# A change to a kernel

A Trainium2 kernel in raw Bass. Each change is traced through the code before it is run; then its result is given, and at the end why.

## The reference

~~~python
import numpy as np
import jax
import jax.numpy as jnp
def _softmax(x, axis=-1):
    return jax.nn.softmax(x, axis=axis)
def _gelu(x):
    return jax.nn.gelu(x, approximate=True)
def _silu(x):
    return jax.nn.silu(x)
def _sigmoid(x):
    return jax.nn.sigmoid(x)
def _layernorm(x, axis=-1, eps=1e-05):
    m = jnp.mean(x, axis=axis, keepdims=True)
    v = jnp.var(x, axis=axis, keepdims=True)
    return (x - m) / jnp.sqrt(v + eps)
def _scatter_add(tgt, idx, src, axis=0):
    return tgt.at[idx].add(src)
def _segment_sum(src, seg, n):
    return jax.ops.segment_sum(src, seg, n)
kernel_name = 'mk_adj_resnorm_d1_adj_r2_64b2d9'
def setup_inputs(seed: int=0):
    np.random.seed(seed)
    _w = jnp.asarray
    def _rec_inputs():
        import jax
        import jax.numpy as jnp
        _gk = jax.random.key(seed)
        x = -0.0002928 + 1 * jax.random.normal(jax.random.fold_in(_gk, 1), (8192, 256), jnp.float32)
        _a = jax.random.bernoulli(jax.random.fold_in(_gk, 2), 0.000244141, (8192, 8192))
        _a = jnp.logical_or(_a, jnp.eye(8192, dtype=bool))
        _af = _a.astype(jnp.float32)
        _af = _af * jax.random.uniform(jax.random.fold_in(_gk, 3), (8192, 8192), jnp.float32, 0.05, 1)
        adj = _af
        return (x, adj)
    x, adj = _rec_inputs()
    def _L0_gnn_setup():
        import jax, jax.numpy as jnp
        import numpy as np
        def _bin_sign(v):
            return jnp.sign(v)
        def _bin_sign_z(v):
            return jnp.maximum(jnp.sign(v), 0.0)
        key = jax.random.key(seed)
        k1, k2, k3 = jax.random.split(key, 3)
        N, D_IN, D_OUT = (4096, 256, 256)
        x = jax.random.normal(k1, (N, D_IN), dtype=jnp.float32)
        support = jax.random.uniform(k2, (N, N), dtype=jnp.float32)
        weight = jax.random.normal(k3, (D_OUT, D_IN), dtype=jnp.float32)
        return {'x': x, 'support': support, 'weight': weight}
    _L0_gnn_all = _L0_gnn_setup()
    _L0_gnn_in = {k: v for k, v in _L0_gnn_all.items() if k in ('weight',)}
    del _L0_gnn_all
    return {'x': x, 'adj': adj, 'L0_gnn_weight': _L0_gnn_in['weight']}
def reference(x, adj, L0_gnn_weight):
    import jax
    import jax.numpy as jnp
    def _L0_gnn_ref(x, support, weight):
        import jax, jax.numpy as jnp
        import numpy as np
        def _bin_sign(v):
            return jnp.sign(v)
        def _bin_sign_z(v):
            return jnp.maximum(jnp.sign(v), 0.0)
        bw = _bin_sign(weight)
        ba = _bin_sign_z(x)
        xw = ba @ bw.T
        out = support @ xw
        return jax.nn.relu(out)
    x = _layernorm(x + _L0_gnn_ref(x, adj, L0_gnn_weight), axis=-1)
    return x
_drawn_inputs = setup_inputs
def setup_inputs(seed=0):
    import zlib
    import numpy as np
    out = dict(_drawn_inputs(seed))
    spreads = {}
    factors = {}
    for name, (base, spread) in spreads.items():
        noise = np.random.default_rng([zlib.crc32(name.encode()), seed]).standard_normal(out[name].shape)
        drawn = base * np.exp(spread * noise) if base else spread * noise
        out[name] = jnp.asarray(drawn.astype(out[name].dtype))
    for name, factor in factors.items():
        out[name] = (out[name] * factor).astype(out[name].dtype)
    return out
~~~

## The kernel

This version passes the check below. Lines that stand in the diff are not repeated here, as marked.

~~~python
import concourse.bass as bass
from concourse import mybir
from contextlib import ExitStack
P = 128
Q = 32
G = P // Q
BANK = 512
def build(nc, x, adj, w, out):
    f32, f32r, bf16 = mybir.dt.float32, mybir.dt.float32r, mybir.dt.bfloat16
    ALU = mybir.AluOpType
    ACT = mybir.ActivationFunctionType
    N, D = x.shape
    MB = BANK
# ... lines 14 to 66 stand in the diff
        def sb(name, shape, dt):
            return ctx.enter_context(nc.sbuf_tensor(name, shape, dt))
        def sem(name):
            return ctx.enter_context(nc.semaphore(name))
        with nc.sbuf_tensor("x_sb", [P, CH * KB, D], f32) as x_sb:
            pass
        xw = sb("xw", [P, CH * KB, D], f32r)
        raw = sb("raw", [P, SLOTS, NT * KG], f32)
        turned = sb("turned", [P, TP, UE], f32)
        hi = sb("hi", [P, RING, UE], f32r)
        lo = sb("lo", [P, RING, UE], f32r)
        rows = sb("rows", [P, MT, D], f32)
        relu = sb("relu", [P, DH, MB], f32)
        ident = sb("ident", [P, P], f32)
        ident_b = sb("ident_b", [P, P], bf16)
        stats = sb("stats", [P, MT, 6], f32)
        mv = sb("mv", [P, MT, 2], f32)
        std = sb("std", [P, MT], f32)
        rstd = sb("rstd", [P, MT], f32)
        shift = sb("shift", [P, MT], f32)
        eps = sb("eps", [P, 1], f32)
        flat = [t.rearrange("p a b -> p (a b)") for t in (relu[:], rows[:])]
        step_x = flat[0].bitcast(bf16).rearrange("p (s k d) -> p s k d", s=STEP_BUFS, k=GK)
        step_xT = flat[1].bitcast(bf16).rearrange("p (s k a n) -> p s k a n", s=2, k=GK, a=DH)
        w_sb, w_neg = (flat[1][:, i * DH * D:(i + 1) * DH * D].rearrange("p (a i) -> p a i", a=DH) for i in range(2))
        sign_w = sb("sign_w", [P, DH, D], bf16)
        sign_wT = sb("sign_wT", [P, DH, D], bf16)
        ps = ctx.enter_context(nc.psum_tensor("ps", [P, 8 * BANK], f32))
# ... lines 95 to 108 stand in the diff
        zeroed = sem("zeroed")
        idents_made = sem("idents_made")
        w_negs = sem("w_negs")
        signs_made = sem("signs_made")
        signs_turned = sem("signs_turned")
# ... lines 114 to 121 stand in the diff
        his_made = sem("his_made")
        p_los_made = sem("p_los_made")
        v_los_made = sem("v_los_made")
        units_used = sem("units_used")
        first_halves = sem("first_halves")
        relus_made = sem("relus_made")
        relus_turned = sem("relus_turned")
        sums_made = sem("sums_made")
        stats_made = sem("stats_made")
        mvs_made = sem("mvs_made")
        stds_made = sem("stds_made")
        rstds_made = sem("rstds_made")
        shifts_made = sem("shifts_made")
        blocks_done = sem("blocks_done")
# ... lines 136 to 210 stand in the diff
        def _(pool):
            pool.memset(ident[:], 0.0).then_inc(zeroed, 1)
            pool.memset(ident_b[:], 0.0).then_inc(zeroed, 1)
            pool.memset(eps[:], EPS).then_inc(idents_made, 1)
            pool.wait_ge(zeroed, 2)
# ... lines 216 to 309 stand in the diff
            dve.tensor_scalar(w_neg, w_sb, 0.0, None, ALU.is_lt).then_inc(w_negs, 1)
            dve.wait_ge(w_negs, 1)
# ... lines 312 to 371 stand in the diff
                    add_rows(whole)
                if u == 14:
                    for m in range(MT):
                        make_stats(b, m)
                if u == 15:
                    dve.wait_ge(stats_made, (b + 1) * MT)
                if u == 16:
                    for m in range(MT):
                        last = make_mv(m)
                    last.then_inc(mvs_made, 1)
                if u == 20:
# ... lines 383 to 433 stand in the diff
            last.then_inc(last_piece_done, 1)
        @block.tensor
        def _(pe):
            pe.wait_ge(idents_made, 3)
            pe.wait_ge(signs_made, 1)
            for a in range(DH):
# ... lines 440 to 490 stand in the diff
                        for k in range(UK):
                            for part in (hi, lo):
                                last = product(k, a, part)
                        if a == 0:
                            last.then_inc(first_halves, 1)
                else:
                    for k in range(UK):
                        for a in range(DH):
# ... lines 499 to 530 stand in the diff
    import numpy as _np
    import concourse.bacc as _bacc
    from concourse import mybir as _mybir
    from concourse.bass_utils import run_bass_kernel_spmd as _run
    nc = _bacc.Bacc("TRN2", target_bir_lowering=False, num_devices=1)
    arrays, args = {}, []
    for name in _INS:
        a = _np.ascontiguousarray(inputs[name])
        arrays[f"in_{name}_dram"] = a
        args.append(nc.dram_tensor(f"in_{name}_dram", a.shape, _mybir.dt.from_np(a.dtype), kind="ExternalInput").ap())
    for i, (shape, dtype) in enumerate(_OUTS):
        dt = _mybir.dt.from_np(_np.dtype(dtype))
        args.append(nc.dram_tensor(f"out_{i}_dram", shape, dt, kind="ExternalOutput").ap())
    build(nc, *args)
    r = _run(nc, [arrays], core_ids=[0])
    got = tuple(r.results[0][f"out_{i}_dram"] for i in range(len(_OUTS)))
    return got[0]
~~~

## The check

Each version is built for the chip and then run in the instruction-level simulator with its race detector on. The run must end, and the outputs must be finite and agree with the reference within bounds. A version can fail by a data race, a semaphore race, a deadlock, NaN or inf, wrong values, a read of memory that it has not written, or a refusal by the build. The simulator fills memory that was never written with NaN and refuses most reads of bytes that still belong to an earlier tile.

## Change 1, to the kernel above

~~~diff
--- before.py
+++ after.py
@@ -14,53 +14,43 @@
     NT = MB // Q
     MT = MB // P
     NBLK = N // MB
-    PAIRS = NBLK // 2
     DH = D // P
     SLOTS = 4
     CH = 8
     KC = N // CH
     KG = KC // G
     KB = KG // Q
+    NCHUNK = NBLK * CH
     UK = 2
     UE = UK * MB
     UPC = KB // UK
     UB = CH * UPC
-    UP = 2 * UB
+    UNITS = NBLK * UB
     RING = 6
     V_UNITS = 10
     TP = 4
     EPS = 1e-5
-    UPP = 2
-    PARTS = UB // UPP
-    XPARTS = 8
-    XK = CH * KB // XPARTS
     GK = 4
     GROUPS = CH * KB // GK
     UPG = GK // UK
-    EARLY = 10
-    TURNED = UPP
     STEP_BUFS = 2
-    def late(g, delay):
-        return 3 * (g - EARLY) + delay
-    STEP, TURN, COPY, XW, XW_COPY = 2, 2, 5, 4, 9
-    assert all(late(g, XW_COPY) < g * UPG for g in range(EARLY, GROUPS))
+    BACK_AT = 4
     PIECES = [(NBLK - 1, range(0, MT // 2)), (NBLK, range(MT // 2, MT))]
-    kinds = ["V" if n % UB * V_UNITS % UB < V_UNITS else "P" for n in range(UP)]
-    per_pair = {k: kinds.count(k) for k in "PV"}
-    assert per_pair["P"] % TP == 0 and "VV" not in "".join(kinds + kinds[:1])
-    def known_met(value):
-        return isinstance(value, int) and value <= 0
-    def in_pair(n):
-        return kinds[:n].count(kinds[n])
-    def ordinal(q, n):
-        return q * per_pair[kinds[n]] + in_pair(n)
-    def ring_slot(n):
-        s = n % RING
-        return s, n - RING if n >= RING else max(m for m in range(UP) if m % RING == s) - UP
-    adj_v = adj.rearrange("(q h t i) (c g k) -> q h c g i t k", h=2, t=NT, i=Q, c=CH, g=G)
+    kinds = ["V" if n * V_UNITS % UB < V_UNITS else "P" for n in range(UB)] * NBLK
+    before = {k: [0] * (UNITS + 1) for k in "PV"}
+    for n, kind in enumerate(kinds):
+        for k in "PV":
+            before[k][n + 1] = before[k][n] + (k == kind)
+    assert "VV" not in "".join(kinds) and kinds[-1] == "P"
+    def ordinal(n):
+        return before[kinds[n]][n]
+    X_PIECES = [(0, GK), (GK, GK)] + [(c * KB, KB) for c in range(1, CH)]
+    def piece_of_group(g):
+        return g if g < KB // GK else g * GK // KB + 1
+    adj_v = adj.rearrange("(b t i) (c g k) -> b c g i t k", t=NT, i=Q, c=CH, g=G)
     x_turn = x.rearrange("(c g b j) d -> c g j b d", c=CH, g=G, b=KB)
-    x_rows = x.rearrange("(q h m p) d -> q h p m d", h=2, m=MT, p=P)
-    out_rows = out.rearrange("(q h m p) d -> q h p m d", h=2, m=MT, p=P)
+    x_rows = x.rearrange("(b m p) d -> b p m d", m=MT, p=P)
+    out_rows = out.rearrange("(b m p) d -> b p m d", m=MT, p=P)
     w_rows = w.rearrange("(a p) i -> p a i", p=P)
     ctx = ExitStack()
     with ctx:
@@ -95,14 +85,13 @@
         acc = [[ps[:, (2 * h + a) * BANK:(2 * h + a + 1) * BANK] for a in range(DH)] for h in range(2)]
         back = ps[:, 6 * BANK:8 * BANK].rearrange("p (m d) -> p m d", m=MT)
         turned_v = ps[:, 4 * BANK:6 * BANK]
-        ps_xw = [ps[:, 2 * b * BANK:2 * (b + 1) * BANK].rearrange("p (k d) -> p k d", k=GK) for b in range(2)]
-        xw_buf = [g % 2 if g < EARLY else 1 for g in range(GROUPS)]
+        ps_xw = ps[:, 2 * BANK:4 * BANK].rearrange("p (k d) -> p k d", k=GK)
         ps_xT = [ps[:, b * BANK:(b + 1) * BANK].bitcast(bf16).rearrange("p (k a n) -> p k a n", k=GK, a=DH)
                  for b in (6, 7)]
         ps_wT = ps[:, 4 * BANK:5 * BANK].bitcast(bf16)[:, 0:DH * D].rearrange("p (a d) -> p a d", a=DH)
         w_loaded = sem("w_loaded")
-        x_loaded = [sem(f"x_loaded{i}") for i in range(XPARTS)]
-        parts_loaded = [sem(f"parts_loaded{i}") for i in range(PARTS)]
+        x_loaded = [sem(f"x_loaded{i}") for i in range(len(X_PIECES))]
+        halves_loaded = [sem(f"halves_loaded{i}") for i in range(2)]
         adj_loaded = [sem(f"adj_loaded{s}") for s in range(SLOTS)]
         rows_loaded = sem("rows_loaded")
         rows_stored = sem("rows_stored")
@@ -114,8 +103,7 @@
         signs_copied = sem("signs_copied")
         steps_made = sem("steps_made")
         steps_turned = sem("steps_turned")
-        early_steps_copied = sem("early_steps_copied")
-        late_steps_copied = sem("late_steps_copied")
+        steps_copied = sem("steps_copied")
         xw_made = sem("xw_made")
         xw_copied = sem("xw_copied")
         units_turned = sem("units_turned")
@@ -136,75 +124,60 @@
         last_piece_done = sem("last_piece_done")
         block = ctx.enter_context(nc.Block())
         LOWER, UPPER = range(0, G // 2), range(G // 2, G)
-        IN_TURNS = [g for both in zip(LOWER, UPPER) for g in both]
-        def start_chunk(eng, q, h, c, quadrants):
-            dst = raw[:, c % SLOTS, :].rearrange("p (t k) -> p t k", t=NT)
+        def raw_view(ch):
+            return raw[:, ch % SLOTS, :].rearrange("p (t k) -> p t k", t=NT)
+        def start_chunk(eng, ch, quadrants):
             for g in quadrants:
-                eng.dma_start(dst[g * Q:(g + 1) * Q], adj_v[q, h, c, g]).then_inc(adj_loaded[c % SLOTS], 16)
+                eng.dma_start(raw_view(ch)[g * Q:(g + 1) * Q],
+                              adj_v[ch // CH, ch % CH, g]).then_inc(adj_loaded[ch % SLOTS], 16)
+        def start_half(eng, i, quadrants):
+            k0, k1 = i * KG // 2, (i + 1) * KG // 2
+            for g in quadrants:
+                eng.dma_start(raw_view(0)[g * Q:(g + 1) * Q, :, k0:k1],
+                              adj_v[0, 0, g, :, :, k0:k1]).then_inc(halves_loaded[i], 16)
+        def start_x(eng, i, quadrants):
+            first, count = X_PIECES[i]
+            c, k = first // KB, first % KB
+            for g in quadrants:
+                eng.dma_start(x_sb[g * Q:(g + 1) * Q, first:first + count],
+                              x_turn[c, g, :, k:k + count]).then_inc(x_loaded[i], 16)
         @block.sync
         def _(sp):
             sp.dma_start(w_sb, w_rows).then_inc(w_loaded, 16)
-            def load_x(i):
-                c, k = i * XK // KB, i * XK % KB
-                for g in IN_TURNS:
-                    sp.dma_start(x_sb[g * Q:(g + 1) * Q, i * XK:(i + 1) * XK],
-                                 x_turn[c, g, :, k:k + XK]).then_inc(x_loaded[i], 16)
-            def load_part(i):
-                c, u = i * UPP // UPC, i * UPP % UPC
-                k0, k1 = u * UK * Q, (u + UPP) * UK * Q
-                dst = raw[:, c % SLOTS, :].rearrange("p (t k) -> p t k", t=NT)
-                if c >= SLOTS:
-                    sp.wait_ge(units_turned, (c - SLOTS) * UPC + u + UPP)
-                for g in IN_TURNS:
-                    sp.dma_start(dst[g * Q:(g + 1) * Q, :, k0:k1],
-                                 adj_v[0, 0, c, g, :, :, k0:k1]).then_inc(parts_loaded[i], 16)
-            def load_chunk(q, h, c):
-                n = (q * 2 + h) * CH + c
-                sp.wait_ge(units_turned, (n - SLOTS + 1) * UPC)
-                start_chunk(sp, q, h, c, LOWER)
-            def block_before(q, h):
-                return (q, 0) if h else (q - 1, 1)
-            def store_rows(q, h):
-                sp.wait_ge(blocks_done, q * 2 + h + 1)
-                sp.dma_start(out_rows[q, h], rows[:]).then_inc(rows_stored, 16)
-            def load_rows(q, h):
-                b = q * 2 + h
-                if known_met(b):
+            for i in range(2):
+                start_x(sp, i, LOWER)
+                start_half(sp, i, LOWER)
+            def load_chunk(ch):
+                if ch >= SLOTS:
+                    sp.wait_ge(units_turned, (ch - SLOTS + 1) * UPC)
+                start_chunk(sp, ch, LOWER)
+            def store_rows(b):
+                sp.wait_ge(blocks_done, b + 1)
+                sp.dma_start(out_rows[b], rows[:]).then_inc(rows_stored, 16)
+            def load_rows(b):
+                if b == 0:
                     sp.wait_ge(xw_made, GROUPS)
                 else:
                     sp.wait_ge(rows_stored, b * 16)
-                sp.dma_start(rows[:], x_rows[q, h]).then_inc(rows_loaded, 16)
-            def load_block_0():
-                early = EARLY * GK // XK
-                for i in range(early - 1):
-                    load_x(i)
-                for i in range(PARTS):
-                    for j in range(early, XPARTS):
-                        if late(j * XK // GK, STEP) == i * UPP:
-                            load_x(j)
-                    load_part(i)
-                    if i == 0:
-                        load_x(early - 1)
-            def load_block(q, h):
+                sp.dma_start(rows[:], x_rows[b]).then_inc(rows_loaded, 16)
+            for c in range(1, CH):
+                start_x(sp, c + 1, LOWER)
+                load_chunk(c)
+            for b in range(1, NBLK):
                 for c in range(CH):
-                    load_chunk(q, h, c)
-                    if c == 2 and not known_met(q * 2 + h - 1):
-                        store_rows(*block_before(*block_before(q, h)))
+                    load_chunk(b * CH + c)
+                    if c == 2 and b >= 2:
+                        store_rows(b - 2)
                     if c == 3:
-                        load_rows(*block_before(q, h))
-            load_block_0()
-            load_block(0, 1)
-            for q in range(1, PAIRS):
-                for h in range(2):
-                    load_block(q, h)
-            store_rows(PAIRS - 1, 0)
-            load_rows(PAIRS - 1, 1)
+                        load_rows(b - 1)
+            store_rows(NBLK - 2)
+            load_rows(NBLK - 1)
             for b, ms in PIECES:
                 if b == NBLK - 1:
                     sp.wait_ge(blocks_done, NBLK)
                 else:
                     sp.wait_ge(last_piece_done, 1)
-                sp.dma_start(out_rows[PAIRS - 1, 1, :, ms[0]:ms[-1] + 1],
+                sp.dma_start(out_rows[NBLK - 1, :, ms[0]:ms[-1] + 1],
                              rows[:, ms[0]:ms[-1] + 1]).then_inc(rows_stored, 16)
             sp.wait_ge(rows_stored, (NBLK - 1 + len(PIECES)) * 16)
         @block.gpsimd
@@ -216,94 +189,86 @@
             for m in (ident, ident_b):
                 pool.affine_select(out=m[:], in_=m[:], compare_op=ALU.not_equal, fill=1.0, base=0,
                                    pattern=[[-1, P]], channel_multiplier=1).then_inc(idents_made, 1)
-            def pair(q):
-                for n in range(UP):
-                    if kinds[n] != "P":
-                        continue
-                    t = in_pair(n) % TP
-                    s, _ = ring_slot(n)
-                    pool.wait_ge(his_made, q * UP + n + 1)
-                    pool.tensor_tensor(lo[:, s], turned[:, t], hi[:, s].bitcast(f32),
+            for n in range(UNITS):
+                if kinds[n] == "P":
+                    pool.wait_ge(his_made, n + 1)
+                    pool.tensor_tensor(lo[:, n % RING], turned[:, ordinal(n) % TP], hi[:, n % RING].bitcast(f32),
                                        ALU.subtract).then_inc(p_los_made, 1)
-            for q in range(PAIRS):
-                pair(q)
         @block.scalar
         def _(act):
-            def copy_late_step(n):
+            def copy_step(n):
                 act.wait_ge(steps_turned, n + 1)
-                act.wait_ge(xw_made, n - 1)
-                act.activation(step_xT[:, n % 2], ps_xT[n % 2], ACT.Copy).then_inc(late_steps_copied, 1)
+                if n >= 2:
+                    act.wait_ge(xw_made, n - 1)
+                act.activation(step_xT[:, n % 2], ps_xT[n % 2], ACT.Copy).then_inc(steps_copied, 1)
             def copy_xw(n):
                 act.wait_ge(xw_made, n + 1)
-                act.activation(xw[:, n * GK:(n + 1) * GK], ps_xw[xw_buf[n]], ACT.Copy).then_inc(xw_copied, 1)
-            def make_hi(q, n):
-                s, prev = ring_slot(n)
-                act.wait_ge(units_turned, q * UP + n + 1)
-                if not known_met(q * UP + prev + 1):
-                    act.wait_ge(units_used, q * UP + prev + 1)
-                t = in_pair(n)
-                src = turned[:, t % TP] if kinds[n] == "P" else turned_v
-                act.activation(hi[:, s], src, ACT.Copy).then_inc(his_made, 1)
-            def make_relu(q, h):
-                b = q * 2 + h
+                act.activation(xw[:, n * GK:(n + 1) * GK], ps_xw, ACT.Copy).then_inc(xw_copied, 1)
+            def make_hi(n):
+                act.wait_ge(units_turned, n + 1)
+                if n >= RING:
+                    act.wait_ge(units_used, n - RING + 1)
+                src = turned[:, ordinal(n) % TP] if kinds[n] == "P" else turned_v
+                act.activation(hi[:, n % RING], src, ACT.Copy).then_inc(his_made, 1)
+            def make_relu(b):
                 act.wait_ge(first_halves, b + 1)
-                if not known_met(b):
+                if b:
                     act.wait_ge(relus_turned, b * MT)
                 for a in range(DH):
                     if a == 1:
                         act.wait_ge(units_used, (b + 1) * UB)
-                    act.activation(relu[:, a], acc[h][a], ACT.Relu).then_inc(relus_made, 1)
-            def make_std(b, ms):
-                act.wait_ge(mvs_made, b + 1)
+                    act.activation(relu[:, a], acc[b % 2][a], ACT.Relu).then_inc(relus_made, 1)
+            def make_std(n, ms):
+                act.wait_ge(mvs_made, n + 1)
                 act.activation(std[:, ms], mv[:, ms, 1], ACT.Sqrt, bias=eps[:]).then_inc(stds_made, 1)
-            def normalise(b, m, last):
-                act.wait_ge(shifts_made, b + 1)
+            def normalise(n, m, last):
+                act.wait_ge(shifts_made, n + 1)
                 done = act.activation(rows[:, m], rows[:, m], ACT.Identity,
                                       bias=shift[:, m:m + 1], scale=rstd[:, m:m + 1])
                 if last:
                     done.then_inc(blocks_done, 1)
-            def ending(q, h, u):
+            def ending(b, u):
                 if u == RING - 1:
-                    make_relu(q, h)
+                    make_relu(b)
                 if u == 18:
-                    make_std(q * 2 + h, slice(0, MT))
+                    make_std(b, slice(0, MT))
                 if 22 <= u < 22 + MT:
-                    normalise(q * 2 + h, u - 22, u - 22 == MT - 1)
-            def load_chunk_after(q, n):
-                later, c = divmod(n // UPC + SLOTS, 2 * CH)
-                in_block_0 = known_met(q) and n // UPC + SLOTS < CH
-                beyond_the_end = isinstance(q, int) and q + later >= PAIRS
-                if n % UPC == UPC - 1 and not in_block_0 and not beyond_the_end:
-                    start_chunk(act, q + later, c // CH, c % CH, UPPER)
-            def pair(q):
-                for n in range(UP):
-                    if not (known_met(q) and n < TURNED):
-                        make_hi(q, n)
-                        load_chunk_after(q, n)
-                    for g in range(EARLY, GROUPS):
-                        if known_met(q) and n == late(g, COPY):
-                            copy_late_step(g)
-                        if known_met(q) and n == late(g, XW_COPY):
-                            copy_xw(g)
-                    if n < UB and not known_met(q):
-                        ending(q - 1, 1, n)
-                    if n >= UB:
-                        ending(q, 0, n - UB)
-            act.wait_ge(idents_made, 3)
-            for g in range(EARLY - XK // GK):
-                copy_xw(g)
-            for n in range(TURNED):
-                make_hi(0, n)
-            for g in range(EARLY - XK // GK, EARLY):
-                copy_xw(g)
-            for q in range(PAIRS):
-                pair(q)
-            make_relu(PAIRS - 1, 1)
-            for b, ms in PIECES:
-                make_std(b, slice(ms[0], ms[-1] + 1))
-            b, ms = PIECES[0]
+                    normalise(b, u - 22, u - 22 == MT - 1)
+            for i in range(2):
+                start_x(act, i, UPPER)
+                start_half(act, i, UPPER)
+            start_x(act, 2, UPPER)
+            start_chunk(act, 1, UPPER)
+            copy_step(0)
+            start_x(act, 3, UPPER)
+            start_chunk(act, 2, UPPER)
+            copy_xw(0)
+            for n in range(UNITS):
+                make_hi(n)
+                if n == 0:
+                    copy_step(1)
+                if n == 1:
+                    start_x(act, 4, UPPER)
+                    start_chunk(act, 3, UPPER)
+                ch = n // UPC + SLOTS
+                if n % UPC == UPC - 1 and ch < NCHUNK:
+                    if ch < CH:
+                        start_x(act, ch + 1, UPPER)
+                    start_chunk(act, ch, UPPER)
+                if n < UB:
+                    g = n // UPG + 1
+                    if n % UPG and 2 <= g < GROUPS:
+                        copy_step(g)
+                    if n % UPG and g - 1 >= 1:
+                        copy_xw(g - 1)
+                else:
+                    ending(n // UB - 1, n % UB)
+            make_relu(NBLK - 1)
+            for n, ms in PIECES:
+                make_std(n, slice(ms[0], ms[-1] + 1))
+            n, ms = PIECES[0]
             for m in ms:
-                normalise(b, m, m == ms[-1])
+                normalise(n, m, m == ms[-1])
         @block.vector
         def _(dve):
             dve.wait_ge(w_loaded, 16)
@@ -312,60 +277,50 @@
             dve.scalar_tensor_tensor(out=sign_w[:], in0=w_sb, scalar=0.0, in1=w_neg,
                                      op0=ALU.is_gt, op1=ALU.subtract).then_inc(signs_made, 1)
             def make_step(n):
-                dve.wait_ge(x_loaded[n * GK // XK], G * 16)
+                dve.wait_ge(x_loaded[piece_of_group(n)], G * 16)
                 if n >= STEP_BUFS:
                     dve.wait_ge(steps_turned, n - STEP_BUFS + 1)
                 dve.tensor_scalar(step_x[:, n % STEP_BUFS], x_sb[:, n * GK:(n + 1) * GK], 0.0, None,
                                   ALU.is_gt).then_inc(steps_made, 1)
-            def copy_early_step(n):
-                dve.wait_ge(steps_turned, n + 1)
-                if n >= 2:
-                    dve.wait_ge(xw_made, n - 1)
-                dve.tensor_copy(step_xT[:, n % 2], ps_xT[n % 2]).then_inc(early_steps_copied, 1)
-            dve.wait_ge(signs_turned, 1)
-            dve.tensor_copy(sign_wT[:], ps_wT).then_inc(signs_copied, 1)
-            def turn(q, n):
-                h, c, u = n // UB, n % UB // UPC, n % UPC
-                s = c % SLOTS
-                if known_met(q) and n < UB:
-                    if n % UPP == 0:
-                        dve.wait_ge(parts_loaded[n // UPP], G * 16)
+            def turn(n):
+                ch, u = n // UPC, n % UPC
+                if ch == 0:
+                    if u % 2 == 0:
+                        dve.wait_ge(halves_loaded[u // 2], G * 16)
                 elif u == 0:
-                    dve.wait_ge(adj_loaded[s], ((q * 2 + h - 1) * (CH // SLOTS) + c // SLOTS + 1) * G * 16)
-                t = in_pair(n)
-                if known_met(q) and n == 0:
-                    dve.wait_ge(signs_copied, 1)
+                    dve.wait_ge(adj_loaded[ch % SLOTS], (ch // SLOTS + (ch % SLOTS > 0)) * G * 16)
                 if kinds[n] == "P":
-                    dst = turned[:, t % TP]
-                    if not known_met(ordinal(q, n) - TP + 1):
-                        dve.wait_ge(p_los_made, ordinal(q, n) - TP + 1)
+                    dst = turned[:, ordinal(n) % TP]
+                    if ordinal(n) >= TP:
+                        dve.wait_ge(p_los_made, ordinal(n) - TP + 1)
                 else:
                     dst = turned_v
-                    if not known_met(ordinal(q, n)):
-                        dve.wait_ge(v_los_made, ordinal(q, n))
-                src = raw[:, c % SLOTS, :].rearrange("p (t k j) -> p k t j", t=NT, j=Q)[:, u * UK:(u + 1) * UK]
+                    if n == 0:
+                        dve.wait_ge(signs_copied, 1)
+                    else:
+                        dve.wait_ge(v_los_made, ordinal(n))
+                src = raw[:, ch % SLOTS, :].rearrange("p (t k j) -> p k t j", t=NT, j=Q)[:, u * UK:(u + 1) * UK]
                 dve.transpose(dst.rearrange("p (k t j) -> p k t j", k=UK, j=Q), src).then_inc(units_turned, 1)
-            def make_lo(q, n):
-                s, _ = ring_slot(n)
-                dve.wait_ge(his_made, q * UP + n + 1)
-                dve.tensor_tensor(lo[:, s], turned_v[:, :],
-                                  hi[:, s].bitcast(f32), ALU.subtract).then_inc(v_los_made, 1)
+            def make_lo(n):
+                dve.wait_ge(his_made, n + 1)
+                dve.tensor_tensor(lo[:, n % RING], turned_v[:, :],
+                                  hi[:, n % RING].bitcast(f32), ALU.subtract).then_inc(v_los_made, 1)
             def add_rows(ms):
                 dve.tensor_tensor(rows[:, ms], back[:, ms], rows[:, ms], ALU.add).then_inc(sums_made, 1)
-            def make_stats(b, m):
-                dve.wait_ge(sums_made, b + 1)
+            def make_stats(n, m):
+                dve.wait_ge(sums_made, n + 1)
                 dve.bn_stats(stats[:, m], rows[:, m]).then_inc(stats_made, 1)
             def make_mv(m):
                 return dve.bn_aggr(mv[:, m], stats[:, m])
-            def make_rstd(b, ms):
-                dve.wait_ge(stds_made, b + 1)
+            def make_rstd(n, ms):
+                dve.wait_ge(stds_made, n + 1)
                 dve.reciprocal(rstd[:, ms], std[:, ms]).then_inc(rstds_made, 1)
-            def make_shift(b, ms):
-                dve.wait_ge(rstds_made, b + 1)
+            def make_shift(n, ms):
+                dve.wait_ge(rstds_made, n + 1)
                 dve.scalar_tensor_tensor(out=shift[:, ms], in0=mv[:, ms, 0], scalar=-1.0, in1=rstd[:, ms],
                                          op0=ALU.mult, op1=ALU.mult).then_inc(shifts_made, 1)
-            def ending(q, h, u):
-                b, whole = q * 2 + h, slice(0, MT)
+            def ending(b, u):
+                whole = slice(0, MT)
                 if u == 13:
                     dve.wait_ge(relus_turned, (b + 1) * MT)
                     dve.wait_ge(rows_loaded, (b + 1) * 16)
@@ -383,51 +338,37 @@
                     make_rstd(b, whole)
                 if u == 21:
                     make_shift(b, whole)
-            def pair(q):
-                for n in range(UP):
-                    for g in range(EARLY, GROUPS):
-                        if known_met(q) and n == late(g, STEP):
-                            make_step(g)
-                    if not (known_met(q) and n < TURNED):
-                        turn(q, n)
-                    if n and kinds[n - 1] == "V" and not (known_met(q) and n < TURNED):
-                        make_lo(q, n - 1)
-                    if n < UB and not known_met(q):
-                        ending(q - 1, 1, n)
-                    if n >= UB:
-                        ending(q, 0, n - UB)
             make_step(0)
-            for g in range(1, EARLY):
-                if g == EARLY - XK // GK:
-                    copy_early_step(g - 1)
-                    for n in range(TURNED):
-                        turn(0, n)
-                    for n in range(TURNED - 1):
-                        if kinds[n] == "V":
-                            make_lo(0, n)
-                make_step(g)
-                if g != EARLY - XK // GK:
-                    copy_early_step(g - 1)
-            copy_early_step(EARLY - 1)
-            assert kinds[-1] == "P"
-            for q in range(PAIRS):
-                pair(q)
+            dve.wait_ge(signs_turned, 1)
+            dve.tensor_copy(sign_wT[:], ps_wT).then_inc(signs_copied, 1)
+            for n in range(UNITS):
+                turn(n)
+                if n == 0:
+                    make_step(1)
+                if n and kinds[n - 1] == "V":
+                    make_lo(n - 1)
+                c = n // UPC + 1
+                if n % UPC == UPC - 1 and c < CH:
+                    for g in range(c * KB // GK, (c + 1) * KB // GK):
+                        make_step(g)
+                if n >= UB:
+                    ending(n // UB - 1, n % UB)
             dve.wait_ge(rows_loaded, NBLK * 16)
-            for b, ms in PIECES:
+            for n, ms in PIECES:
                 dve.wait_ge(relus_turned, (NBLK - 1) * MT + ms[-1] + 1)
                 add_rows(slice(ms[0], ms[-1] + 1))
                 for m in ms:
-                    make_stats(b, m)
+                    make_stats(n, m)
                 dve.wait_ge(stats_made, (NBLK - 1) * MT + ms[-1] + 1)
                 for m in ms:
                     last = make_mv(m)
                 last.then_inc(mvs_made, 1)
-            b, ms = PIECES[0]
-            make_rstd(b, slice(ms[0], ms[-1] + 1))
-            make_shift(b, slice(ms[0], ms[-1] + 1))
-            b, ms = PIECES[1]
-            make_rstd(b, slice(ms[0], ms[-1] + 1))
-            dve.wait_ge(rstds_made, b + 1)
+            n, ms = PIECES[0]
+            make_rstd(n, slice(ms[0], ms[-1] + 1))
+            make_shift(n, slice(ms[0], ms[-1] + 1))
+            n, ms = PIECES[1]
+            make_rstd(n, slice(ms[0], ms[-1] + 1))
+            dve.wait_ge(rstds_made, n + 1)
             for m in ms:
                 last = dve.tensor_scalar(rows[:, m], rows[:, m], mv[:, m, 0:1], rstd[:, m:m + 1],
                                          ALU.subtract, ALU.mult)
@@ -440,51 +381,35 @@
                 for i in range(DH):
                     last = pe.transpose(ps_wT[:, i, a * P:(a + 1) * P], sign_w[:, a, i * P:(i + 1) * P], ident_b[:])
             last.then_inc(signs_turned, 1)
-            def wait_step_copied(n):
-                if n < EARLY:
-                    pe.wait_ge(early_steps_copied, n + 1)
-                else:
-                    pe.wait_ge(late_steps_copied, n + 1 - EARLY)
             def turn_step(n):
                 pe.wait_ge(steps_made, n + 1)
                 if n >= 2:
-                    wait_step_copied(n - 2)
+                    pe.wait_ge(steps_copied, n - 1)
                 for k in range(GK):
                     for i in range(DH):
                         last = pe.transpose(ps_xT[n % 2][:, k, i], step_x[:, n % STEP_BUFS, k, i * P:(i + 1) * P],
                                             ident_b[:])
                 last.then_inc(steps_turned, 1)
             def make_xw(n):
-                wait_step_copied(n)
-                if n >= 2:
-                    pe.wait_ge(xw_copied, max(m for m in range(n) if xw_buf[m] == xw_buf[n]) + 1)
+                pe.wait_ge(steps_copied, n + 1)
+                if n >= 1:
+                    pe.wait_ge(xw_copied, n)
                 for k in range(GK):
                     for i in range(DH):
-                        last = pe.matmul(ps_xw[xw_buf[n]][:, k], step_xT[:, n % 2, k, i], sign_wT[:, i],
+                        last = pe.matmul(ps_xw[:, k], step_xT[:, n % 2, k, i], sign_wT[:, i],
                                          start=(i == 0), stop=(i == DH - 1))
                 last.then_inc(xw_made, 1)
-            turn_step(0)
-            pe.wait_ge(signs_copied, 1)
-            for g in range(1, EARLY):
-                if g == EARLY - XK // GK:
-                    make_xw(g - 1)
-                turn_step(g)
-                if g != EARLY - XK // GK:
-                    make_xw(g - 1)
-            make_xw(EARLY - 1)
-            def use_unit(q, n):
-                h, u = n // UB, n % UB
-                s, _ = ring_slot(n)
-                if known_met(q) and n == 0:
-                    pe.wait_ge(xw_copied, EARLY)
-                if known_met(q) and n < UB and n % UPG == 0 and n // UPG >= EARLY:
-                    pe.wait_ge(xw_copied, n // UPG + 1)
-                if u == 0 and not known_met(q):
-                    pe.wait_ge(relus_made, ((q - 1) * 2 + h + 1) * DH)
-                pe.wait_ge(p_los_made if kinds[n] == "P" else v_los_made, ordinal(q, n) + 1)
+            def use_unit(n):
+                b, u = n // UB, n % UB
+                if b == 0 and u % UPG == 0:
+                    pe.wait_ge(xw_copied, u // UPG + 1)
+                if u == 0 and b >= 2:
+                    pe.wait_ge(relus_made, (b - 1) * DH)
+                pe.wait_ge(p_los_made if kinds[n] == "P" else v_los_made, ordinal(n) + 1)
                 def product(k, a, part):
                     step = u * UK + k
-                    return pe.matmul(acc[h][a], xw[:, step, a * P:(a + 1) * P], part[:, s, k * MB:(k + 1) * MB],
+                    return pe.matmul(acc[b % 2][a], xw[:, step, a * P:(a + 1) * P],
+                                     part[:, n % RING, k * MB:(k + 1) * MB],
                                      start=(step == 0 and part is hi), stop=(step == CH * KB - 1 and part is lo))
                 if u == UB - 1:
                     for a in range(DH):
@@ -499,32 +424,31 @@
                             for part in (hi, lo):
                                 last = product(k, a, part)
                 last.then_inc(units_used, 1)
-            def turn_back(q, h):
-                if not known_met(q * 2 + h):
-                    pe.wait_ge(sums_made, q * 2 + h)
+            def turn_back(b):
+                if b:
+                    pe.wait_ge(sums_made, b)
                 for a in range(DH):
-                    pe.wait_ge(relus_made, (q * 2 + h) * DH + a + 1)
+                    pe.wait_ge(relus_made, b * DH + a + 1)
                     for m in range(MT):
                         last = pe.transpose(back[:, m, a * P:(a + 1) * P], relu[:, a, m * P:(m + 1) * P],
                                             ident[:])
                         if a == DH - 1:
                             last.then_inc(relus_turned, 1)
-            BACK_AT = 4
-            def pair(q):
-                for n in range(UP):
-                    for g in range(EARLY, GROUPS):
-                        if known_met(q) and n == late(g, TURN):
-                            turn_step(g)
-                        if known_met(q) and n == late(g, XW):
-                            make_xw(g)
-                    use_unit(q, n)
-                    if n == BACK_AT and not known_met(q):
-                        turn_back(q - 1, 1)
-                    if n == UB + BACK_AT:
-                        turn_back(q, 0)
-            for q in range(PAIRS):
-                pair(q)
-            turn_back(PAIRS - 1, 1)
+            turn_step(0)
+            pe.wait_ge(signs_copied, 1)
+            make_xw(0)
+            turn_step(1)
+            for n in range(UNITS):
+                use_unit(n)
+                if n < UB and n % UPG == 0:
+                    g = n // UPG
+                    if g + 1 < GROUPS:
+                        make_xw(g + 1)
+                    if g + 2 < GROUPS:
+                        turn_step(g + 2)
+                if n >= UB and n % UB == BACK_AT:
+                    turn_back(n // UB - 1)
+            turn_back(NBLK - 1)
 _INS = ['x', 'adj', 'L0_gnn_weight']
 _OUTS = [((8192, 256), 'float32')]
 def kernel(**inputs):
~~~

### Trace

1. Hunks in order.
- Constants: paired, part-wise scheduling becomes flat `UNITS`, `kinds`, `before`, `ordinal(n)`, `X_PIECES`; DRAM views become per-block.
- PSUM: `ps_xw` becomes one buffer, banks 2-3. `ps_xT` stays in banks 6, 7, `ps_wT` in bank 4, `turned_v` in 4-5, `acc[h][a]` in bank 2h+a, `back` in 6-7.
- Semaphores: `halves_loaded[2]` replaces `parts_loaded`; `steps_copied` replaces the early and late pair; `x_loaded` has one per piece.
- Sync and scalar queues: sync loads the LOWER quadrants, scalar the UPPER.
- Gpsimd, scalar, vector and tensor loops are flattened; step copies move to scalar.

2. Sizes. N=8192, D=256, NT=16, MT=4, NBLK=16, DH=2, CH=8, KC=1024, KG=256, KB=8, UPC=4, UB=32, UNITS=512, GROUPS=16, UPG=2. `X_PIECES` is (0,4), (4,4), (8,8), ..., (56,8): 9 pieces. `piece_of_group`: g=0 gives 0, g=1 gives 1, g=2 gives 8//8+1=2, g=15 gives 60//8+1=8. Each matches its piece.

3. Kinds. n*10%32<10 within a block: n=0 gives 0 V, 4 gives 8 V, 7 gives 6 V, 10 gives 4, 13 gives 2, 16 gives 0, 20, 23, 26, 29. That is ten V per block and no VV. n=31 gives 310%32=22, P. n=32 is V again after a P. The assert holds.

4. x loads on aliased memory. `x_sb` is allocated and released, then `xw`, `raw`, ... are allocated. x_sb has 64*256*4 = 64 KiB per partition and `xw` has the same shape and width, so `x_sb` lies exactly over `xw`. Does `copy_xw(n)` overwrite x not yet stepped? It writes indices n*4..n*4+3, the bytes of group n, after `xw_made` n+1, which follows `steps_made` n+1. `make_step(n)` read exactly that group. Closed by `pe.wait_ge(steps_made, n + 1)`.

5. Other aliases. `step_x` is on `relu` (2*512*4 = 4 KiB; step_x 2*4*256*2 = 4 KiB). `step_xT` is on `rows` (4 KiB; 2*4*2*128*2 = 4 KiB), and `w_sb`, `w_neg` are also on `rows` at 2 KiB each. `copy_step(0)` writes step_xT slot 0, the bytes of w_sb. The reads of w_sb end with `signs_made`; tensor waits `signs_made` 1 before the sign transposes, and `turn_step(0)` comes after on the same queue. `copy_step(0)` waits `steps_turned` 1, which is later than that wait, so the order carries through. Slot 1 over w_neg is ordered alike.

6. First `relu` write: `make_relu(0)` at n=32+5=37 on scalar, after `first_halves` 1, which follows tensor's whole first block, so all `turn_step`s are done with `step_x`. `rows` first load: `sp.wait_ge(xw_made, GROUPS)`, the last read of step_xT. Closed.

7. Semaphores for the loads. Chunk 0 uses `halves_loaded[0]` and `[1]`, two quadrants from each queue: 4*16=64=`G * 16`. `adj_loaded[0]` therefore first counts at chunk 4: threshold (4//4+0)*64=64, and chunk 8 gives 128. Slot 1: chunk 1 (0+1)*64, chunk 5 128. Counts agree. Can chunk 8's increments meet chunk 4's wait? Sync issues ch 8 after `units_turned` (8-4+1)*4=20, after chunk 4 is turned; scalar issues ch 8 at n=19 after `make_hi(19)` waits units_turned 20. Chunk 4's turns come after its wait. Closed.

8. Half ranges: `i*KG//2` gives 0..128 and 128..256; unit u covers k in u*64..u*64+64. u=0 waits half 0, u=2 half 1. Vector turns u=1 after u=0 on its queue. Covered.

9. Scalar chunk trips. Before the loop: x pieces 0,1 with both halves, x 2, chunk 1, x 3, chunk 2. n=1: x 4, chunk 3. n=3: ch=4<8, x 5 and chunk 4. n=7: x 6, ch 5; n=11: x 7; n=15: x 8, ch 7. Sync: c=1..7 issues x c+1 and chunk c, pieces 2..8. All pieces have four quadrants.

10. Now deadlock in the prologue. Vector: step 0; sign_wT copy; n=0: turn(0) waits halves_loaded[0] and signs_copied, make_step(1) waits x piece 1. n=1: turn(1) P, ordinal 0; make_lo(0) waits his_made 1. n=2, n=3: turn; after turn(3), steps for c=1: groups 2, 3. n=7: groups 4, 5.
`make_step(2)` waits steps_turned 1; `make_step(3)` waits steps_turned 2.
Tensor: turn_step(0), signs_copied, make_xw(0) needs steps_copied 1; turn_step(1) needs steps_made 2; use_unit(0) needs xw_copied 1 and v_los 1; make_xw(1) needs steps_copied 2, xw_copied 1; turn_step(2) needs steps_made 3 and steps_copied 1.
Scalar: copy_step(0), copy_xw(0), make_hi(0), copy_step(1), make_hi(1), then n=1: g=1, g>=2 fails, g-1=0 fails. make_hi(2), make_hi(3); n=3: g=2, copy_step(2) waits steps_turned 3, xw_made 1; copy_xw(1).

11. Does that chain close? At n=3 scalar waits on turn_step(2), which waits steps_made 3 by vector after turn(3), whose slot needs no `p_los_made` (ordinals 0,1,2 for n=1,2,3). Tensor's use_unit(0), make_xw(1), turn_step(2) are reachable. After that: use_unit(1), use_unit(2) needs xw_copied 2 from scalar n=3 and p_los; make_xw(2) needs steps_copied 3; turn_step(3) needs steps_made 4: vector issues make_step(3) after turn(3) with steps_turned 2, met. Scalar n=5: g=3, copy_step(3), make_hi(5) first needs turn(5). Vector then runs turn(4) V (v_los_made 1, met), turn(5), make_lo(4) waits his_made 5, which scalar reaches after n=3. turn(5) P ordinal 3. turn(6) ordinal 4 needs p_los 1. Fine.

12. A middle trip: scalar n=6 needs units_used 1, met by tensor's early unit. Scalar n=7: copy_step(4) needs turn_step(4), issued by tensor after use_unit(4) (g=2); use_unit(4) needs xw_copied 3, done by scalar n=5, and v_los_made 2. steps_made 5 is made by vector after turn(7), with make_step(4) needing steps_turned 3. make_step(5) needs steps_turned 4, by tensor after use_unit(2). turn(7) is V and needs v_los_made 2 from make_lo(4). Closed. General: scalar n=2g-3 waits turn_step(g) after use_unit(2g-4); that needs xw_copied g-1, done at scalar n=2g-5. Vector makes groups 2c, 2c+1 after turn(4c-1); scalar needs group 2c at n=4c-1. At c=7: n=27, group 14; n=29 group 15; n=31: g=16 fails the bound, copy_xw(15).  Good: xw_copied 16 is met by n=31 and use_unit(30) needs it; `make_hi(31)` needs units_used 26, available.

13. PSUM sharing while xw groups run during block 0. `acc[0]` is banks 0-1, `ps_xw` 2-3, `turned_v` 4-5, `ps_xT` 6-7. Block 1 takes acc[1] in banks 2-3: use_unit(32) is after use_unit(30)'s xw_copied 16. `back` in 6-7: turn_back(0) at n=36 follows relus_made, by scalar after copy_step(15). `ps_wT` in bank 4 is read by vector's sign_wT copy, and turn(0) waits `signs_copied`. Disjoint.

14. Bank 4-5: transpose on vector writes `turned_v`, scalar reads it for hi, vector reads it in make_lo after his_made n+1; the next V turn waits v_los_made. Does scalar's read overlap? `his_made` orders it. `ps_xT[n%2]`: turn_step(n) waits steps_copied n-1, that is, copy of n-2 done. `ps_xw`: make_xw(n) waits xw_copied n; copy_xw waits xw_made n+1. Closed.

15. Is `step_xT` slot n%2 safe? copy_step(n) waits xw_made n-1, that is, group n-2 done. step_x slot waits steps_turned n-1. Closed.

16. `hi`/`lo` ring: hi slot n%6 waits units_used n-5, unit n-6 done, and the lo writers wait his_made n+1, which follows that. For hi being overwritten, unit n-6's lo had to precede its use. `turned` slot: p_los_made ordinal-3 covers the gpsimd read; scalar's read precedes via his_made. `units_used` is incremented on the unit's last matmul; matmuls complete in program order.

17. raw reuse: chunk ch waits units_turned (ch-3)*4, the end of chunk ch-4. Chunk 4 over slot 0 waits 4. Scalar same through make_hi. Closed.

18. Accumulators at b>=2: relus_made (b-1)*DH covers block b-2. Relu of block b waits units_used for a=1 and `first_halves` for a=0; different banks. In the last unit a=0 runs whole before a=1, so a scalar read of bank 2h while tensor writes bank 2h+1 shares no bank.

19. Endings. Vector at n=45: relus_turned 4, rows_loaded 16. Sync load_rows(0) comes at b=1, c=3: chunk 11 waits units_turned 32, and `load_rows` waits xw_made 16. Vector n=45 is later; rows loaded before. store_rows(0) at b=2, c=2: chunk 18 waits 60, blocks_done 1 at scalar n=57; then load_rows(1) waits rows_stored 16. Scalar chunk issue has no direct wait on sync. Vector u=13 of block 2 (n=77) needs rows_loaded 32, after chunk 19 needing units_turned 64. Met. Tail: store_rows(14), load_rows(15), then pieces; threshold (15+2)*16=272 over 15+2 stores.

20. Tail counts: mvs_made 16 at n=15, 17 at n=16 pieces; sums_made 16, 17; rstds_made waits 16, 17. `turn_back(15)` waits sums_made 15. The first piece's `normalise` waits shifts_made 16, blocks_done 16=NBLK. The numbers close.

21. Same-queue reads: make_mv waits stats_made at u=15; shift waits rstds. Across queues, normalise waits shifts. Scalar's `make_std` waits mvs_made; a later bn_aggr rewriting mv at u=16 follows shift on one engine, ordered by the wait on sums_made, raised after blocks_done.

22. Weighing. No fault was met. The riskiest access is `copy_xw` writing over `x_sb`, closed by `pe.wait_ge(steps_made, n + 1)`; next is the scalar wait at n=2g-3, which closes by step 12. Lines between hunks were read only as printed. The forecast is a pass.

Verdict before the run: it passes the check (chance of passing: 87 in 100).

### Result

The version passed the check. It also gave the right result on a Trainium2 chip.

## Why change 1 passed

A near version deadlocked:

~~~text
DeadlockException: Deadlock detected!
simulate(): machine quiescent with 38 timeline(s) still parked — deadlock:
  core 0 I-1253: parked on SemWait { wait: SyncWait { sync_type: semaphore, id: 125, ant_name: Some("steps_turned"), wait_mode: sem_ge_imm, wait_value: Some(2), wait_reg: None }, receive_overhead_ns: 8 }
  core 0 I-3374: parked on SemWait { wait: SyncWait { sync_type: semaphore, id: 130, ant_name: Some("his_made"), wait_mode: sem_ge_imm, wait_value: Some(1), wait_reg: None }, receive_overhead_ns: 7 }
[cut]
~~~

From that version to this one:

~~~diff
--- before.py
+++ after.py
@@ -241,5 +241,4 @@
             start_chunk(act, 1, UPPER)
             copy_step(0)
-            copy_step(1)
             start_x(act, 3, UPPER)
             start_chunk(act, 2, UPPER)
@@ -247,4 +246,6 @@
             for n in range(UNITS):
                 make_hi(n)
+                if n == 0:
+                    copy_step(1)
                 if n == 1:
                     start_x(act, 4, UPPER)
@@ -343,8 +344,8 @@
             for n in range(UNITS):
                 turn(n)
+                if n == 0:
+                    make_step(1)
                 if n and kinds[n - 1] == "V":
                     make_lo(n - 1)
-                if n == 1:
-                    make_step(1)
                 c = n // UPC + 1
                 if n % UPC == UPC - 1 and c < CH:
~~~

At startup the two ends of a possible wait ring are one unit apart. Vector runs `turn(0)`, `make_step(1)`, `turn(1)`, `make_lo(0)`; scalar runs `copy_step(0)`, `copy_xw(0)`, `make_hi(0)`, `copy_step(1)`. `make_step(1)` precedes the wait for `his_made` 1, and `make_hi(0)` precedes the wait for `steps_turned` 2, so neither engine holds back what the other awaits.

The near version put `copy_step(1)` before `make_hi(0)`, and ran `make_step(1)` at n == 1, after `make_lo(0)`. Scalar then parks on `steps_turned` 2. Tensor's `turn_step(1)` needs `steps_made` 2, from a `make_step(1)` queued behind `make_lo(0)`, which needs `his_made` 1, from the `make_hi(0)` queued behind scalar's parked copy. The message prints the waits on `steps_turned` 2 and `his_made` 1; the pair is therefore scalar's `copy_step(1)` and vector's `make_lo(0)`, since gpsimd first waits for `his_made` 2.

The rule comes from the code: each engine's instruction waits in its own order, so a cycle through three queues never ends. By the code, either move alone would break this ring; not run.

The trace in hindsight. The forecast was right. Step 10 wrote out the deciding order, `make_step(1)` before `make_lo(0)` and `make_hi(0)` before `copy_step(1)`, but neither it nor step 11 named the ring through `his_made` 1 and `steps_made` 2. Step 12 is false in "scalar n=2g-3 waits turn_step(g)": `g = n // UPG + 1` at odd n gives n=2g-1, as its own n=7 for g=4 shows. Its "done at scalar n=2g-5" should be 2g-3, as its n=5 for g=4 shows. Step 22 repeats "n=2g-3". The closure survives these. Step 6 is inexact in "tensor's whole first block": `first_halves` 1 is raised after the a == 0 half of unit 31, with the a == 1 half still to come; every `turn_step` is earlier on tensor's queue, so its conclusion stands. Step 4 assumed that `xw` lands exactly over the released `x_sb`, which is the allocator's doing and not printed. The pass settles startup and the tail counts in the simulator; the chip run also gave the right result.

To carry over. When prologue work is folded into a unit loop shared by several engine queues, write each queue's first two trips side by side and follow every wait to the instruction that meets it, checking that no queue places that instruction behind a wait that depends on it.
